# Last layer: the three-way bf16 split of the support matrix moved from the vector engine to tensor-engine subtraction in PSUM with scalar-engine copies

A Trainium2 kernel in raw Bass, reviewed for correctness before it was run.

## The reference

~~~python
import numpy as np
import jax
import jax.numpy as jnp
def _softmax(x, axis=-1):
    return jax.nn.softmax(x, axis=axis)
def _gelu(x):
    return jax.nn.gelu(x, approximate=True)
def _silu(x):
    return jax.nn.silu(x)
def _sigmoid(x):
    return jax.nn.sigmoid(x)
def _layernorm(x, axis=-1, eps=1e-05):
    m = jnp.mean(x, axis=axis, keepdims=True)
    v = jnp.var(x, axis=axis, keepdims=True)
    return (x - m) / jnp.sqrt(v + eps)
def _scatter_add(tgt, idx, src, axis=0):
    return tgt.at[idx].add(src)
def _segment_sum(src, seg, n):
    return jax.ops.segment_sum(src, seg, n)
kernel_name = 'mk_adj_resnorm_d4_adj_r2_c8e243'
def setup_inputs(seed: int=0):
    np.random.seed(seed)
    _w = jnp.asarray
    def _rec_inputs():
        import jax
        import jax.numpy as jnp
        _gk = jax.random.key(seed)
        x = -0.000929 + 1 * jax.random.normal(jax.random.fold_in(_gk, 1), (4096, 64), jnp.float32)
        _a = jax.random.bernoulli(jax.random.fold_in(_gk, 2), 0.000976562, (4096, 4096))
        _a = jnp.logical_or(_a, jnp.swapaxes(_a, -1, -2))
        _a = jnp.logical_or(_a, jnp.eye(4096, dtype=bool))
        _af = _a.astype(jnp.float32)
        _af = _af * jax.random.uniform(jax.random.fold_in(_gk, 3), (4096, 4096), jnp.float32, 0.05, 1)
        adj = _af
        return (x, adj)
    x, adj = _rec_inputs()
    def _L0_gnn_setup():
        import jax, jax.numpy as jnp
        import numpy as np
        N = 8192
        F_IN = 64
        F_OUT = 64
        key = jax.random.key(seed)
        k1, k2, k3 = jax.random.split(key, 3)
        inp = jax.random.normal(k1, (N, F_IN), dtype=jnp.float32)
        adj = jax.random.uniform(k2, (N, N), dtype=jnp.float32)
        limit = np.sqrt(6.0 / (F_IN + F_OUT)).astype(np.float32)
        W = jax.random.uniform(k3, (F_IN, F_OUT), dtype=jnp.float32, minval=-limit, maxval=limit)
        b = jnp.zeros((F_OUT,), dtype=jnp.float32)
        return {'input': inp, 'adj': adj, 'W': W, 'b': b}
    _L0_gnn_all = _L0_gnn_setup()
    _L0_gnn_in = {k: v for k, v in _L0_gnn_all.items() if k in ('W', 'b')}
    del _L0_gnn_all
    def _L1_gnn_setup():
        import jax, jax.numpy as jnp
        import numpy as np
        N = 8192
        D_IN = 64
        D_OUT = 64
        EDGE_P = 0.002
        key = jax.random.key(seed)
        kx, ka, kw = jax.random.split(key, 3)
        X = jax.random.normal(kx, (N, D_IN), dtype=jnp.float32)
        adj = (jax.random.uniform(ka, (N, N)) < EDGE_P).astype(jnp.float32)
        W = jax.random.normal(kw, (D_OUT, 2 * D_IN), dtype=jnp.float32) * (1.0 / np.sqrt(2 * D_IN))
        return {'X': X, 'adj': adj, 'W': W}
    _L1_gnn_all = _L1_gnn_setup()
    _L1_gnn_in = {k: v for k, v in _L1_gnn_all.items() if k in ('W',)}
    del _L1_gnn_all
    def _L2_gnn_setup():
        import jax, jax.numpy as jnp
        import numpy as np
        N = 2048
        D = 64
        NUM_LAYERS = 2
        THETA0 = 0.000244
        THETA_MAX = 0.0003
        LAM = 0.1
        TAU = 1.0
        EPS = 1e-06
        H_DENSITY = 0.005
        def _safe_norm(x, axis):
            return jnp.sqrt(jnp.maximum(jnp.sum(x * x, axis=axis), 1e-16))
        def _layer(x, H, W, Theta, Wq, bq, Wv, bv, iteration):
            scale = D ** (-0.5)
            theta_base = THETA0 + (1.0 - np.exp(-LAM * iteration)) * (THETA_MAX - THETA0)
            th_comp = theta_base
            th_edge = min(theta_base, 0.8)
            th_node = min(theta_base, 0.7)
            structural = _safe_norm(x @ W, axis=1)
            Q = x @ Wq + bq
            V = x @ Wv + bv
            edge_feat = H.T @ V
            att = Q @ edge_feat.T * scale * H
            att = jax.nn.softmax(att, axis=1)
            att_scores = att.mean(axis=0)
            importance = 0.5 * structural + 0.5 * att_scores
            comp_scores = jax.nn.softmax(importance / TAU)
            comp_mask = comp_scores >= th_comp
            x_comp = x * comp_mask[:, None]
            nrm = jnp.maximum(_safe_norm(x_comp, axis=1), 1e-08)
            xn = x_comp / nrm[:, None]
            cos = xn @ xn.T
            edge_scores = jax.nn.softmax(cos * H / TAU, axis=1)
            edge_mask = (edge_scores >= th_edge) & comp_mask[:, None]
            H_pruned = H * edge_mask
            connectivity = H_pruned.sum(axis=1)
            feat_mag = _safe_norm(x_comp, axis=1)
            node_scores = jax.nn.softmax(connectivity * feat_mag / TAU)
            connected = (H_pruned * edge_mask).sum(axis=1) > 0
            node_mask = (node_scores >= th_node) & connected
            x_final = x_comp * node_mask[:, None]
            vdeg = jnp.maximum(H_pruned.sum(axis=1), EPS)
            edeg = jnp.maximum(H_pruned.sum(axis=0), EPS)
            dv_isqrt = 1.0 / jnp.sqrt(vdeg)
            de_inv = 1.0 / edeg
            transformed = x_final @ W
            agg = H_pruned.T * dv_isqrt[None, :] @ transformed
            agg = agg * de_inv[:, None]
            msg = dv_isqrt[:, None] * (H_pruned @ agg)
            msg = msg @ Theta
            return jax.nn.relu(msg)
        key = jax.random.key(seed)
        ks = jax.random.split(key, 8)
        xav = 0.125
        X = jax.random.normal(ks[0], (N, D), jnp.float32) * 0.05
        W = jax.random.normal(ks[1], (D, D), jnp.float32) * xav
        Theta = jax.random.normal(ks[2], (D, D), jnp.float32) * xav
        Wq = jax.random.normal(ks[3], (D, D), jnp.float32) * xav
        bq = jnp.zeros((D,), jnp.float32)
        Wv = jax.random.normal(ks[4], (D, D), jnp.float32) * xav
        bv = jnp.zeros((D,), jnp.float32)
        H = (jax.random.uniform(ks[7], (N, N)) < H_DENSITY).astype(jnp.float32)
        return {'X': X, 'W': W, 'Theta': Theta, 'Wq': Wq, 'bq': bq, 'Wv': Wv, 'bv': bv, 'H': H}
    _L2_gnn_all = _L2_gnn_setup()
    _L2_gnn_in = {k: v for k, v in _L2_gnn_all.items() if k in ('W', 'Theta', 'Wq', 'bq', 'Wv', 'bv')}
    del _L2_gnn_all
    def _L3_gnn_setup():
        import jax, jax.numpy as jnp
        import numpy as np
        N, D_IN, D_OUT = (4096, 64, 64)
        MAX_NEIGH = 100
        DECAY = 0.5
        key = jax.random.key(seed)
        k1, k2, k3, k4 = jax.random.split(key, 4)
        stdv = 1.0 / np.sqrt(D_OUT)
        inputs = {'input': jax.random.normal(k1, (N, D_IN), dtype=jnp.float32), 'adj': jax.random.randint(k2, (N, N), 0, 2).astype(jnp.float32), 'weight': jax.random.uniform(k3, (D_IN, D_OUT), minval=-stdv, maxval=stdv, dtype=jnp.float32), 'bias': jax.random.uniform(k4, (D_OUT,), minval=-stdv, maxval=stdv, dtype=jnp.float32)}
        return inputs
    _L3_gnn_all = _L3_gnn_setup()
    _L3_gnn_in = {k: v for k, v in _L3_gnn_all.items() if k in ('weight', 'bias')}
    del _L3_gnn_all
    return {'x': x, 'adj': adj, 'L0_gnn_W': _L0_gnn_in['W'], 'L0_gnn_b': _L0_gnn_in['b'], 'L1_gnn_W': _L1_gnn_in['W'], 'L2_gnn_W': _L2_gnn_in['W'], 'L2_gnn_Theta': _L2_gnn_in['Theta'], 'L2_gnn_Wq': _L2_gnn_in['Wq'], 'L2_gnn_bq': _L2_gnn_in['bq'], 'L2_gnn_Wv': _L2_gnn_in['Wv'], 'L2_gnn_bv': _L2_gnn_in['bv'], 'L3_gnn_weight': _L3_gnn_in['weight'], 'L3_gnn_bias': _L3_gnn_in['bias']}
def reference(x, adj, L0_gnn_W, L0_gnn_b, L1_gnn_W, L2_gnn_W, L2_gnn_Theta, L2_gnn_Wq, L2_gnn_bq, L2_gnn_Wv, L2_gnn_bv, L3_gnn_weight, L3_gnn_bias):
    import jax
    import jax.numpy as jnp
    def _L0_gnn_ref(input, adj, W, b):
        import jax, jax.numpy as jnp
        import numpy as np
        N = 8192
        F_IN = 64
        F_OUT = 64
        h = input @ W
        out = adj @ h + b
        return out
    def _L1_gnn_ref(X, adj, W):
        import jax, jax.numpy as jnp
        import numpy as np
        N = 8192
        D_IN = 64
        D_OUT = 64
        EDGE_P = 0.002
        deg = jnp.sum(adj, axis=1, keepdims=True)
        nb_agg = adj @ X / jnp.maximum(deg, 1.0)
        X_cat = jnp.concatenate([X, nb_agg], axis=1)
        out = X_cat @ W.T
        return jax.nn.relu(out)
    def _L2_gnn_ref(X, W, Theta, Wq, bq, Wv, bv, H):
        import jax, jax.numpy as jnp
        import numpy as np
        N = 2048
        D = 64
        NUM_LAYERS = 2
        THETA0 = 0.000244
        THETA_MAX = 0.0003
        LAM = 0.1
        TAU = 1.0
        EPS = 1e-06
        H_DENSITY = 0.005
        def _safe_norm(x, axis):
            return jnp.sqrt(jnp.maximum(jnp.sum(x * x, axis=axis), 1e-16))
        def _layer(x, H, W, Theta, Wq, bq, Wv, bv, iteration):
            scale = D ** (-0.5)
            theta_base = THETA0 + (1.0 - np.exp(-LAM * iteration)) * (THETA_MAX - THETA0)
            th_comp = theta_base
            th_edge = min(theta_base, 0.8)
            th_node = min(theta_base, 0.7)
            structural = _safe_norm(x @ W, axis=1)
            Q = x @ Wq + bq
            V = x @ Wv + bv
            edge_feat = H.T @ V
            att = Q @ edge_feat.T * scale * H
            att = jax.nn.softmax(att, axis=1)
            att_scores = att.mean(axis=0)
            importance = 0.5 * structural + 0.5 * att_scores
            comp_scores = jax.nn.softmax(importance / TAU)
            comp_mask = comp_scores >= th_comp
            x_comp = x * comp_mask[:, None]
            nrm = jnp.maximum(_safe_norm(x_comp, axis=1), 1e-08)
            xn = x_comp / nrm[:, None]
            cos = xn @ xn.T
            edge_scores = jax.nn.softmax(cos * H / TAU, axis=1)
            edge_mask = (edge_scores >= th_edge) & comp_mask[:, None]
            H_pruned = H * edge_mask
            connectivity = H_pruned.sum(axis=1)
            feat_mag = _safe_norm(x_comp, axis=1)
            node_scores = jax.nn.softmax(connectivity * feat_mag / TAU)
            connected = (H_pruned * edge_mask).sum(axis=1) > 0
            node_mask = (node_scores >= th_node) & connected
            x_final = x_comp * node_mask[:, None]
            vdeg = jnp.maximum(H_pruned.sum(axis=1), EPS)
            edeg = jnp.maximum(H_pruned.sum(axis=0), EPS)
            dv_isqrt = 1.0 / jnp.sqrt(vdeg)
            de_inv = 1.0 / edeg
            transformed = x_final @ W
            agg = H_pruned.T * dv_isqrt[None, :] @ transformed
            agg = agg * de_inv[:, None]
            msg = dv_isqrt[:, None] * (H_pruned @ agg)
            msg = msg @ Theta
            return jax.nn.relu(msg)
        x = X
        for it in range(NUM_LAYERS):
            x = _layer(x, H, W, Theta, Wq, bq, Wv, bv, it)
        return x
    def _L3_gnn_ref(input, adj, weight, bias):
        import jax, jax.numpy as jnp
        import numpy as np
        N, D_IN, D_OUT = (4096, 64, 64)
        MAX_NEIGH = 100
        DECAY = 0.5
        support = input @ weight
        mask = (adj != 0).astype(support.dtype)
        rank = jnp.cumsum(mask, axis=1)
        deg = rank[:, -1:]
        k = jnp.minimum(deg, float(MAX_NEIGH))
        pos = rank - (deg - k)
        w = mask * jnp.where(pos > 0, DECAY ** (k - pos), 0.0)
        out = w @ support + bias
        return out
    x = _layernorm(x + _L0_gnn_ref(x, adj, L0_gnn_W, L0_gnn_b), axis=-1)
    x = _layernorm(x + _L1_gnn_ref(x, adj, L1_gnn_W), axis=-1)
    x = _layernorm(x + _L2_gnn_ref(x, L2_gnn_W, L2_gnn_Theta, L2_gnn_Wq, L2_gnn_bq, L2_gnn_Wv, L2_gnn_bv, adj), axis=-1)
    x = _layernorm(x + _L3_gnn_ref(x, adj, L3_gnn_weight, L3_gnn_bias), axis=-1)
    return x
_drawn_inputs = setup_inputs
def setup_inputs(seed=0):
    import zlib
    import numpy as np
    out = dict(_drawn_inputs(seed))
    spreads = {'L0_gnn_b': (0.0, 0.1), 'L2_gnn_bq': (0.0, 0.1), 'L2_gnn_bv': (0.0, 0.1)}
    factors = {}
    for name, (base, spread) in spreads.items():
        noise = np.random.default_rng([zlib.crc32(name.encode()), seed]).standard_normal(out[name].shape)
        drawn = base * np.exp(spread * noise) if base else spread * noise
        out[name] = jnp.asarray(drawn.astype(out[name].dtype))
    for name, factor in factors.items():
        out[name] = (out[name] * factor).astype(out[name].dtype)
    return out
~~~

## The kernel before

This version passed the check below.

Parts that the change does not touch are left out, as marked.

~~~python
import concourse.bass as bass
from concourse import mybir
from contextlib import ExitStack, contextmanager
import numpy as np
F32 = mybir.dt.float32
BF16 = mybir.dt.bfloat16
I32 = mybir.dt.int32
I16 = mybir.dt.int16
ALU = mybir.AluOpType
ACT = mybir.ActivationFunctionType
AX = mybir.AxisListType
P = 128
N = 4096
F = 64
NB = N // P
HALF = N // 2
HB = NB // 2
BANK = 512
LN_EPS = 1e-5
DEG_EPS = 1e-6
NORM_FLOOR = 1e-16
FEAT_FLOOR = 1e-8
NEG_HUGE = -3.0e38
REFUSE = 1.0e30
MAX_NEIGH = 100
ONE_EXPONENT = 2 ** 23
ONE_EXPONENT_B = 2 ** 7
THETAS = [0.000244 + (1.0 - float(np.exp(-0.1 * it))) * (0.0003 - 0.000244) for it in range(2)]
# ... lines 29 to 52 left out
def build(nc, d):
    ctx = ExitStack()
    with ctx:
        def sb(name, shape, dt=F32):
            return ctx.enter_context(nc.sbuf_tensor(name, shape, dt))
        ps = ctx.enter_context(nc.psum_tensor("ps", [P, 8, BANK], F32))
# ... lines 59 to 108 left out
        Hp = nc.dram_tensor("pruned", (NB, P, N), F32, kind="Internal").ap()
        starts_kept = nc.dram_tensor("row_starts", (P, N), BF16, kind="Internal").ap()
# ... lines 111 to 114 left out
        def phase(name, ahead=()):
            made = list(ahead)
            def sem(n):
                s = nc.alloc_semaphore(f"{name}_{n}")
# ... lines 119 to 124 left out
        def loads_ahead(name):
            return [nc.alloc_semaphore(f"{name}_row_block_loaded{s}") for s in range(8)]
# ... lines 127 to 180 left out
        QB = NB // 4
        TURN = (3, 2, 0, 1)
        def part(a, k):
            return a[:, QB * k:QB * k + QB]
        class LayerNorm:
# ... lines 186 to 189 left out
            def scalar(self, act, centred):
                for k in range(4):
                    act.wait_ge(self.centred, k + 1)
                    nc.scalar.activation(part(tmp, k), part(centred, k), ACT.Square).then_inc(self.squared, 1)
                self.root(act)
            def root(self, act):
# ... lines 196 to 233 left out
            def square_part(self, act, y, j):
                act.wait_ge(self.centred, j + 1)
                nc.scalar.activation(part(tmp, TURN[j]), part(y, TURN[j]), ACT.Square).then_inc(self.squared, 1)
            def variances(self, dve, do):
                for k in range(4):
# ... lines 239 to 254 left out
        def duplicate(pe, w, folded, k):
# ... lines 256 to 259 left out
            return last
        def take_duplicates(copy, dst, k, taken):
            for c in (2 * k, 2 * k + 1):
                for h in range(2):
                    last = copy(even_odd(dst)[:, h, 4 * c:4 * c + 4, :],
                                ps[:, 2 * (c % 2) + h, :].rearrange("p (m q) -> p m q", q=P))
            last.then_inc(taken, 1)
        def in_order(a, c):
            return a[:, BANK * c:BANK * c + BANK]
        def count_edges(v, src, first):
            if first:
                return v.tensor_scalar(tally, src, 0.0, None, ALU.not_equal)
            return v.scalar_tensor_tensor(out=tally, in0=src, scalar=0.0, in1=tally, op0=ALU.not_equal, op1=ALU.add)
        def edge_products(sem, src, v_done, with_starts=False):
            xw_ready, xw_taken, q_ready, q_taken = (sem(n) for n in ("xw_ready", "xw_taken", "q_ready", "q_taken"))
            norm_ready, root, chain = sem("norm_ready"), sem("root"), sem("edge_step")
# ... lines 276 to 356 left out
        def edge_pass(block, sem, src, begun):
# ... lines 358 to 366 left out
            def _(act):
                for k in range(4):
                    act.wait_ge(fold_ready, k + 1)
                    nc.scalar.copy(bank_of(curT, k), bank_of(fold4b, k)).then_inc(fold_taken, 1)
            @block.vector
            def _(dve):
# ... lines 373 to 405 left out
        def edge_block(n, src):
            for b in range(4):
                for h in range(2):
                    last = nc.tensor.matmul(ps[F * h:F * h + F, 4 + b, :], natural_block(moved, n),
                                            half_bank(src, b, h), start=n == 0, stop=n == NB - 1,
                                            skip_group_check=True)
            return last
        def natural_block(a, b):
            return a[:, bass.ds(b, 1), :].rearrange("p a f -> p (a f)")
        def take_rows(copy, base, groups, taken):
            for g in groups:
                copy(rows[32 * g:32 * g + 1, :], ps[32 * g:32 * g + 1, base:base + 2, :].rearrange("p a b -> p (a b)"))\
                    .then_inc(taken, 1)
        TILES = NB // 2
        def pair_half(half, pair):
# ... lines 421 to 438 left out
        def project_duo(srcT, w, p, bank):
            for c in range(8):
                last = nc.tensor.matmul(ps[:, bank + c // 4, P * (c % 4):P * (c % 4) + P],
                                        srcT[:, P * (8 * p + c):P * (8 * p + c) + P], w[:, :], start=True, stop=True)
            return last
        SLOTS = 8
        DUAL = range(TILES, TILES + TILES // 2)
        KEPT = range(TILES + TILES // 2, 2 * TILES)
        LAST = range(2 * TILES, 3 * TILES)
        LAG = 4
        ON_TENSOR = (*range(1, TILES, 2), *range(28, 32))
# ... lines 450 to 499 left out
        def front(block, sem):
# ... lines 501 to 516 left out
            edge_vector, edge_side, (first_starts, second_starts, roots), starts_stored = \
                edge_products(sem, res, (v_taken, 2), with_starts=True)
            features, query_first, query_second, count_first, count_second, fold_xn, nodes_first, nodes_second = \
                edge_side
# ... lines 521 to 578 left out
            def _(pe):
                def half_products(src, half, pair, stationary, bank, first, last_pair):
                    for e in range(2):
                        for b in range(2):
                            for h in range(2):
                                last = nc.tensor.matmul(ps[F * h:F * h + F, bank + b, :],
                                                        natural_block(stationary, 2 * pair + e),
                                                        half_bank(src[:, e, :], b, h), start=first and e == 0,
                                                        stop=last_pair and e == 1, skip_group_check=True)
                    return last
                def column_sums(src, half):
                    for e in range(2):
                        for c in range(4):
                            last = nc.tensor.matmul(ps[32 * c:32 * c + 1, 4 + half, :], ones[:, :],
                                                    bank_of(src[:, e, :], c), start=False, stop=False,
                                                    skip_group_check=True)
                    return last
                def spare_sums(half, last):
# ... lines 597 to 621 left out
                for half in range(2):
                    nc.tensor.matmul(ps[:, 4 + half, :], zeros_b[:, 0:P], zeros_b[:, :], start=True, stop=False,
                                     skip_group_check=True)
                def first_layer(x):
                    half, pair = tile(x)
# ... lines 627 to 688 left out
            def _(act):
# ... lines 690 to 692 left out
                def copy_residual(i, p):
                    act.wait_ge(first_norm.made, i + 1)
                    nc.scalar.copy(duo(res, p), duo(xw, p)).then_inc(res_copied, 1)
                def take_self(i, p):
                    act.wait_ge(self_folded, i + 1)
                    nc.scalar.copy(duo_columns(curT, p), duo_banks(6)).then_inc(self_fold_taken, 1)
                    act.wait_ge(self_ready, i + 1)
                    nc.scalar.copy(duo(cur, p), duo_nodes(6)).then_inc(self_taken, 1)
                def take_x_fold(i, p):
                    act.wait_ge(x_folded, i + 1)
                    nc.scalar.copy(duo_columns(curT, p), duo_banks(6 - 4 * p)).then_inc(x_fold_taken, 1)
                first_norm.square(act, 0, 1, duo_nodes(2))
                copy_residual(0, 1)
                first_norm.square(act, 1, 0, duo_nodes(0))
                act.wait_ge(spare_summed, 2)
                for half in range(2):
                    nc.scalar.copy(rows[:, BANK * half:BANK * half + BANK], ps[:, 4 + half, :]).then_inc(rows_taken, 1)
                copy_residual(1, 0)
                take_self(0, 1)
# ... lines 712 to 720 left out
            def _(dve):
# ... lines 722 to 736 left out
                do(v.tensor_copy(after_b[:, :], after[:, :]))
                do(v.tensor_scalar(neg_ident_b[:, :], ident[:, :], -1.0, None, ALU.mult))
                for h in range(2):
                    r = slice(F * h, F * h + F)
# ... lines 741 to 760 left out
                def residual(i, p):
                    flat = [duo(a, p).rearrange("p n f -> p (n f)") for a in (cur, res)]
                    dve.wait_ge(nb_ready, i + 1)
                    do(v.tensor_tensor(duo(tmp, p), duo_nodes(2 - 2 * p), per_node_duo(st["rdeg"], p), ALU.mult))
                    dve.wait_ge(self_taken, 2 - i)
                    do(v.tensor_tensor(duo(cur, p), duo(tmp, p), duo(cur, p), ALU.add))
                    dve.wait_ge(res_copied, 2)
                    do(v.scalar_tensor_tensor(out=flat[1], in0=flat[0], scalar=0.0, in1=flat[1],
                                              op0=ALU.max, op1=ALU.add))
                    do(v.reduce_sum(duo(st["mean"], p), duo(res, p), AX.X))
                    do(v.tensor_scalar(duo(st["mean"], p), duo(st["mean"], p), 1.0 / F, None, ALU.mult))
                    v.tensor_tensor(duo(res, p), duo(res, p), per_node_duo(st["mean"], p), ALU.subtract)\
                        .then_inc(second_norm.centred, 1)
                def take_values(i, p):
# ... lines 775 to 863 left out
        SOFT = ("part_max", "all_max", "bias_ready", "part_sum", "all_sum")
        SL3 = 3
        CHUNK = 2 * BANK
        NC = N // CHUNK
        held = [*(stream[:, s, :] for s in range(3)), spare_block, moved_block]
        prod = [stream[:, 3 + s, :] for s in range(3)]
        def score_products(pe, t, scores_ready, chunk_used, stationary, operands):
            for c in range(NC):
                if t.n == 0:
                    pe.wait_ge(*operands[c])
                slot = (NC * t.k + c) % SL3
                wait(pe, chunk_used, t.n * NC + (c - 2))
                rows_n = slice(P * t.block, P * t.block + P)
                for h in range(2):
                    last = nc.tensor.matmul(ps[:, 2 * slot + h, :], stationary[F * h:F * h + F, rows_n],
                                            bank_of(edgeT[F * h:F * h + F, :], c), start=True, stop=True)
                last.then_inc(scores_ready, 1)
        def column_sums_begin():
            for half in range(2):
                nc.tensor.matmul(ps[:, 6 + half, :], zeros_b[:, 0:P], zeros_b[:, :],
                                 start=True, stop=False, skip_group_check=True)
        def take_all_rows(copy, half):
            return copy(rows[:, BANK * half:BANK * half + BANK], ps[:, 6 + half, :])
        def add_column_sums(w, src):
            for half in range(2):
                for g in range(4):
                    last = nc.tensor.matmul(ps[32 * g:32 * g + 1, 6 + half, :], w, bank_of(src, 4 * half + g),
                                            start=False, stop=False, skip_group_check=True)
            return last
        def weighted_scores(dve, t, block_in, out, s, seen, scores_ready, chunk_used, max_ready, between=None):
            for c in range(NC):
                slot = (NC * t.k + c) % SL3
                if between and c == NC - 1:
                    between()
                dve.wait_ge(scores_ready, t.n * NC + (c + 1))
                dve.sem_inc(seen, 1)
                cols = slice(CHUNK * c, CHUNK * c + CHUNK)
                nc.vector.tensor_tensor_reduce(
                    out=out[:, cols], in0=ps[:, 2 * slot:2 * slot + 2, :].rearrange("p a b -> p (a b)"),
                    in1=block_in[:, cols], scale=1.0, scalar=NEG_HUGE, op0=ALU.mult, op1=ALU.max,
                    accum_out=mx4[:, s, c:c + 1]).then_inc(chunk_used, 1)
            dve.wait_ge(chunk_used, t.n * NC + NC)
            nc.vector.tensor_reduce(negmax[:, s:s + 1], mx4[:, s, :], AX.X, ALU.max, negate=True)\
                .then_inc(max_ready, 1)
        def exponentials(act, t, out, s, max_ready, exp_done):
            act.wait_ge(max_ready, t.n + 1)
            nc.scalar.activation(out, out, ACT.Exp, bias=negmax[:, s:s + 1],
                                 accum_out=zsum[:, s:s + 1]).then_inc(exp_done, 1)
        def last_layer(block, sem, next_ahead, norm, msg_taken):
            fold_ready, fold_taken, sup_ready, sup_taken = (
                sem(n) for n in ("last_fold_ready", "last_fold_taken", "support_ready", "support_taken"))
            chain = sem("last_step")
            decay_ready, cleaned, weighed, summed, sup_split = (
                sem(n) for n in ("decay_ready", "decay_cleaned", "edges_weighed", "unit_summed", "support_split"))
            acc_taken, out_made, out_stored = sem("acc_taken"), sem("out_made"), sem("out_stored")
            out_norm = LayerNorm(lambda n: sem("out_" + n))
            SL, QC = 6, 4
            units = 2 * NB
            loaded, starts_loaded = next_ahead[0:SL], next_ahead[SL]
            clean = q2[:, 0:HALF]
            weight = [q2[:, HALF:N].bitcast(BF16)[:, HALF * i:HALF * i + HALF] for i in range(2)]
            support = [stream[:, 5, :].bitcast(BF16)[:, HALF * i:HALF * i + HALF].rearrange("p (n f) -> p n f", f=F)
                       for i in range(3)]
            @block.sync
            def _(sp):
                for m in range(SL, NB):
                    sp.wait_ge(weighed, 2 * QC * (m - SL + 1))
                    sp.dma_start(two_half_blocks(m % SL), half_blocks(m)).then_inc(loaded[m % SL], 16)
                for k in range(4):
                    sp.wait_ge(out_made, k + 1)
                    sp.dma_start(part(d["out"], k), part(cur, k)).then_inc(out_stored, 16)
                sp.wait_ge(out_stored, 64)
            @block.scalar
            def _(act):
                def clean_unit(u):
                    for c in range(QC):
                        act.wait_ge(decay_ready, QC * u + c + 1)
                        nc.scalar.activation(bank_of(clean, c).bitcast(I32), ps[:, c, :].bitcast(I32), ACT.Relu,
                                             bias=less_one_exponent[:, :], scale=1.0).then_inc(cleaned, 1)
                def take_fold(j):
                    act.wait_ge(fold_ready, j + 1)
                    nc.scalar.copy(bank_of(curT, TURN[j]), ps[:, 4 + j, :]).then_inc(fold_taken, 1)
                def take_support(j):
                    act.wait_ge(sup_ready, j + 1)
                    nc.scalar.copy(part(support[0], TURN[j]), part(nat4b, j)).then_inc(sup_taken, 1)
                norm.square_part(act, res, 0)
                norm.square_part(act, res, 1)
                norm.pair_root(act, 0)
                clean_unit(0)
                take_fold(0)
                take_fold(1)
                take_support(0)
                norm.square_part(act, res, 2)
                take_support(1)
                norm.square_part(act, res, 3)
                for u in range(1, units):
                    clean_unit(u)
                    if u == 2:
                        norm.pair_root(act, 1)
                    if u in (4, 5):
                        take_fold(u - 2)
                    if u in (7, 8):
                        take_support(u - 5)
                out_norm.scalar(act, nat4)
            @block.vector
            def _(dve):
                v = nc.vector
                do = Chain(dve, chain)
                def split_support(j):
                    k = TURN[j]
                    dve.wait_ge(sup_taken, j + 1)
                    do(v.tensor_tensor(part(cur, k), part(nat4b, j), part(support[0], k), ALU.subtract))
                    do(v.tensor_copy(part(support[1], k), part(cur, k)))
                    v.tensor_tensor(part(support[2], k), part(cur, k), part(support[1], k), ALU.subtract)\
                        .then_inc(sup_split, 1)
                for u in range(units):
                    m = u // 2
                    if u % 2 == 0:
                        dve.wait_ge(loaded[m % SL], 16 * (m // SL + 1))
                    wait(dve, summed, u - 1)
                    edges = two_half_blocks(m % SL)[:, 1 - u % 2, :]
                    for c in range(QC):
                        dve.wait_ge(cleaned, QC * u + c + 1)
                        v.scalar_tensor_tensor(out=bank_of(weight[u % 2], c), in0=bank_of(edges, c), scalar=0.0,
                                               in1=bank_of(clean, c), op0=ALU.not_equal, op1=ALU.mult)\
                            .then_inc(weighed, 1)
                    if u == 0:
                        split_support(0)
                        split_support(1)
                    if u == 1:
                        norm.pair_variance(dve, do, 1)
                    if u == 2:
                        norm.pair_scale(dve, do, res, 1)
                    if u in (9, 10):
                        split_support(u - 7)
                dve.wait_ge(summed, units)
                for b in range(4):
                    c = slice(BANK * b, BANK * b + BANK)
                    v.scalar_tensor_tensor(out=accT[:, c], in0=fold4b[:, c], scalar=b3[:, :], in1=curT[:, c],
                                           op0=ALU.add, op1=ALU.add).then_inc(acc_taken, 1)
                out_norm.variances(dve, do)
                out_norm.scale(dve, do, cur, nat4, out_made)
            @block.tensor
            def _(pe):
                def begin(half):
                    for c in range(QC):
                        wait(pe, cleaned, half * QC * (NB - 1) + half * (c + 1))
                        for h in range(2):
                            last = nc.tensor.matmul(ps[F * h:F * h + F, c, :], ident_b[:, F * h:F * h + F],
                                                    bank_of(starts, QC * half + c), start=True, stop=False,
                                                    skip_group_check=True)
                        last.then_inc(decay_ready, 1)
                def halve(u, c):
                    pe.wait_ge(weighed, QC * u + c + 1)
                    if u % NB == NB - 1:
                        return
                    for h in range(2):
                        last = nc.tensor.matmul(ps[F * h:F * h + F, c, :], neg_ident_b[:, F * h:F * h + F],
                                                bank_of(weight[u % 2], c), start=False, stop=False,
                                                skip_group_check=True)
                    last.then_inc(decay_ready, 1)
                def add(u, q):
                    half, k = divmod(u, NB)
                    for i in range(3):
                        for h in range(2):
                            last = nc.tensor.matmul(ps[F * h:F * h + F, 4 + 2 * half + q, :],
                                                    natural_block(support[i], NB - 1 - k),
                                                    bank_of(weight[u % 2], 2 * q + h), start=k == 0 and i == 0,
                                                    stop=k == NB - 1 and i == 2, skip_group_check=True)
                    return last
                def fold_part(j):
                    pe.wait_ge(norm.scaled, j + 1)
                    for c in range(4 * TURN[j], 4 * TURN[j] + 4):
                        last = nc.tensor.transpose(ps[:, 4 + j, P * (c % 4):P * (c % 4) + P], pairs(res)[:, c, :],
                                                   ident[:, :])
                    last.then_inc(fold_ready, 1)
                def support_part(j):
                    pe.wait_ge(fold_taken, j + 1)
                    for c in range(4 * TURN[j], 4 * TURN[j] + 4):
                        last = nc.tensor.matmul(ps[:, 4 + j, P * (c % 4):P * (c % 4) + P], curT[:, P * c:P * c + P],
                                                w3[:, :], start=True, stop=True)
                    last.then_inc(sup_ready, 1)
                pe.wait_ge(starts_loaded, 16)
                pe.wait_ge(msg_taken, 4)
                begin(0)
                fold_part(0)
                fold_part(1)
                support_part(0)
                support_part(1)
                for u in range(units):
                    if u == NB:
                        begin(1)
                    if u in (3, 4):
                        fold_part(u - 1)
                    if u in (6, 7):
                        support_part(u - 4)
                    for q in range(2):
                        for h in range(2):
                            halve(u, 2 * q + h)
                        if q == 0 and u in (0, 16, 24):
                            pe.wait_ge(sup_split, {0: 2, 16: 4, 24: 4}[u])
                        last = add(u, q)
                    last.then_inc(summed, 1)
                pe.wait_ge(acc_taken, 4)
                project(nat4, accT, centre_w, out_norm.centred)
        def attend(block, sem, it, edges_summed, edge_place_free):
            last_it = it == 1
            HELD = 5
            loaded = [sem(f"block_loaded{s}") for s in range(HELD)]
            scores_ready, chunk_used, max_ready = sem("scores_ready"), sem("chunk_used"), sem("max_ready")
            seen = sem("scores_seen")
            exp_done, rz_ready, summed = sem("exp_done"), sem("rz_ready"), sem("block_summed")
            edge_low, edge_high = sem("edge_low_taken"), sem("edge_high_taken")
            seq = [*((28, 29, 26, 27) if last_it else (26, 27, 28, 29)), 30, 31, *range(26)]
            R, LEAD = 3, 8
            @block.vector
            def _(dve):
                for taken, value in (edges_summed, *edge_place_free):
                    dve.wait_ge(taken, value)
                for k in (0, 1):
                    nc.vector.tensor_copy(bank_of(edgeT, k), bank_of(fold4b, k)).then_inc(edge_low, 1)
            @block.scalar
            def _(act):
                for taken, value in (edges_summed, *edge_place_free):
                    act.wait_ge(taken, value)
                for k in (2, 3):
                    nc.scalar.copy(bank_of(edgeT, k), bank_of(fold4b, k)).then_inc(edge_high, 1)
            @block.sync
            def _(sp):
                sp.wait_ge(*edges_summed)
                for n in range(R, NB):
                    wait(sp, chunk_used, (n - (HELD - 1)) * NC)
                    sp.dma_start(held[n % HELD], adj_b[seq[n]]).then_inc(loaded[n % HELD], 16)
            @block.tensor
            def _(pe):
                def column_sum(t):
                    s = t.k % SL3
                    pe.wait_ge(rz_ready, t.n + 1)
                    add_column_sums(rz[:, s:s + 1], prod[s]).then_inc(summed, 1)
                def body(t):
                    score_products(pe, t, scores_ready, chunk_used, q2,
                                   ((edge_low, 1), (edge_low, 2), (edge_high, 1), (edge_high, 2)))
                    if t.n == 0:
                        column_sums_begin()
                    if t.n >= 2:
                        column_sum(t.back(2))
# ... lines 1110 to 1114 left out
            def _(dve):
# ... lines 1116 to 1119 left out
                def body(t):
                    if t.k >= R:
                        dve.wait_ge(loaded[t.k % HELD], 16 * (t.turn(HELD, R) + 1))
                    wait(dve, summed, t.n - 2)
                    weighted_scores(dve, t, held[t.k % HELD], prod[t.k % SL3], t.k % SL3, seen, scores_ready,
                                    chunk_used, max_ready,
# ... lines 1126 to 1130 left out
            def _(act):
                def body(t):
                    exponentials(act, t, prod[t.k % SL3], t.k % SL3, max_ready, exp_done)
                row_blocks(act, 3, LEAD, body, seq)
            return (scores_ready, NB * NC), (summed, NB)
        def prune_and_sum(block, sem, it, scores_done, sums_done):
            th = THETAS[it]
# ... lines 1138 to 1143 left out
            def _(act):
                act.wait_ge(*sums_done)
                take_all_rows(nc.scalar.copy, 1).then_inc(high_taken, 1)
                global_softmax_scalar(act, comp_sems)
            @block.gpsimd
# ... lines 1149 to 1151 left out
            def _(pe):
# ... lines 1153 to 1155 left out
                for c in range(HB):
                    for h in range(2):
                        b = 2 * c + h
                        last = nc.tensor.matmul(fold4b[F * h:F * h + F, P * c:P * c + P],
                                                comp_b[:, b:b + 1].to_broadcast([P, F]), ident_b[:, :],
                                                start=True, stop=True)
                    if c % 4 == 3:
                        last.then_inc(mask_ready, 1)
# ... lines 1164 to 1191 left out
            R = 5
# ... lines 1193 to 1200 left out
            def load_behind(m):
                return m - 6 if m < 9 else m - 5 if m < 24 else m - 4
            summed, rows_ready, deg_ready, inverse_ready, copies_ready, copies_taken = (
                sem(n) for n in ("block_summed", "edge_sums_taken", "edge_sums_ready", "edge_inverse_ready",
                                 "inverse_copied", "inverse_taken"))
# ... lines 1206 to 1285 left out
            def _(pe):
                def column_sum(t):
                    pe.wait_ge(pruned, t.n + 1)
                    add_column_sums(ones[:, :], product[product_of(t.n)]).then_inc(summed, 1)
                def body(t):
                    score_products(pe, t, scores_ready, chunk_used, x2,
# ... lines 1292 to 1302 left out
                def gather(x):
# ... lines 1304 to 1312 left out
                    for k in range(8):
                        h = k % 2
                        last = nc.tensor.matmul(ps[F * h:F * h + F, 4 + g % 2, :],
                                                natural_block(moved, first_row(c) + k), src[:, k, :],
                                                start=c == 0 and k < 2, stop=c == CH - 1 and k >= 6,
                                                skip_group_check=True)
                    last.then_inc(gathered, 1)
                def aggregate(g):
                    pe.wait_ge(aggT_taken, g + 1)
                    wait(pe, agg_scaled, 16 * g)
                    for b in range(16):
                        for q in range(4):
                            last = nc.tensor.matmul(
                                ps[32 * q:32 * q + 32, 6 + b // 8, F * (b % 8):F * (b % 8) + F],
                                aggT[g % 2][:, 32 * b:32 * b + 32], both_w[:, 0:F], start=True, stop=True)
                        if b % 8 == 7:
                            last.then_inc(agg_turned, 1)
                def scatter(g):
                    pe.wait_ge(turned, CH * g + CH)
                    for b in range(16):
                        if b % 4 == 0:
                            pe.wait_ge(agg_scaled, 16 * g + b + 4)
                        for h in range(2):
                            src = turned_pair[(2 * g + h) % 3].rearrange("p (n b r) -> p n b r", n=16, r=32)
                            for q in range(4):
                                r = slice(32 * q, 32 * q + 32)
                                last = nc.tensor.matmul(ps[F * h:F * h + F, q, :], agg[g % 2][r, b, :],
                                                        src[r, :, b, :], start=g == 0 and b == 0,
                                                        stop=g == groups - 1 and b == 15, skip_group_check=True)
                    last.then_inc(scattered, 1)
                for g in range(groups):
# ... lines 1344 to 1347 left out
                    if g == 0:
                        pe.wait_ge(inverse_ready, 1)
                        for q in range(4):
                            for o in range(4):
                                last = nc.tensor.matmul(
                                    ps[32 * o:32 * o + 32, 5, P + NB * q:P + NB * q + NB],
                                    ident[:, 32 * q:32 * q + 32], st["var"][:, :], start=True, stop=True)
                        last.then_inc(copies_ready, 1)
                    aggregate(g)
                scatter(groups - 1)
                pe.wait_ge(msg_taken, 4)
                for pair in ((24, 16), (0, 8)) if last_it else ((0, 8), (24, 16)):
                    for k in range(8):
                        for n in pair:
                            h, m = divmod(place(n + k), 16)
                            at = 8 * TURN.index(n // 8) + k if last_it else n + k
                            last = nc.tensor.matmul(nat4b[:, at, :], accT[F * h:F * h + F, P * m:P * m + P],
                                                    theta[F * h:F * h + F, :], start=True, stop=True)
                    last.then_inc(out_ready, 1)
            @block.vector
            def _(dve):
# ... lines 1369 to 1382 left out
                def body(t):
# ... lines 1384 to 1390 left out
                    if tenants:
                        dve.wait_ge(summed, tenants[-1] + 1)
                    weighted_scores(dve, t, buffer(t), product[s], t.n % 4, seen, scores_ready, chunk_used,
                                    max_ready, (lambda: threshold(t.back(1))) if t.n >= 1 else None)
# ... lines 1395 to 1406 left out
            def _(act):
                global_softmax_scalar(act, node_sems)
                act.wait_ge(deg_floor, 1)
                nc.scalar.activation(st["dv"][:, :], st["dv"][:, :], ACT.Sqrt).then_inc(deg_root, 1)
                act.wait_ge(summed, NB)
                for half in range(2):
                    take_all_rows(nc.scalar.copy, half).then_inc(rows_ready, 1)
                for g in range(groups):
                    act.wait_ge(gathered, CH * g + CH)
                    nc.scalar.copy(aggT[g % 2], ps[:, 4 + g % 2, :]).then_inc(aggT_taken, 1)
                    if g == 0:
                        act.wait_ge(copies_ready, 1)
                        nc.scalar.copy(inverse[:, :, :], ps[:, 5, P:2 * P].rearrange("p (q a) -> p a q", q=4))\
                            .then_inc(copies_taken, 1)
                        act.wait_ge(copies_taken, 1)
# ... lines 1422 to 1429 left out
                for q in (0, 1):
                    nc.scalar.copy(by_place[:, q], ps[:, q, :].rearrange("p (m r) -> p m r", r=32))                            .then_inc(msg_taken, 1)
            @block.gpsimd
            def _(pool):
                global_softmax_pool(pool, node_sems)
            @block.vector
            def _(dve):
# ... lines 1437 to 1463 left out
                for c in range(CH):
                    k = first_row(c) // QB
                    v.tensor_tensor(part(moved, k), part(xw, k), per_node_part(st["node"], k), ALU.mult)\
                        .then_inc(moved_ready, 1)
                dve.wait_ge(deg_ready, 1)
# ... lines 1469 to 1475 left out
                def message(i, k):
                    dve.wait_ge(out_ready, i // 2 + 1)
                    return v.scalar_tensor_tensor(out=part(cur, k), in0=part(nat4b, i if last_it else k), scalar=0.0,
                                                  in1=per_node_part(st["dv"], k), op0=ALU.max, op1=ALU.mult)
                if not last_it:
                    for i, k in enumerate((0, 1, 3, 2)):
                        message(i, k).then_inc(out_taken, 1)
                    return
                for i, k in enumerate(TURN):
                    do(message(i, k))
                    do(v.tensor_tensor(part(res, k), part(res, k), part(cur, k), ALU.add))
                    if i == 2:
                        norm.pair_scale(dve, do, res, 0)
# ... lines 1489 to 1500 left out
        with phase("second_pass", next_ahead) as (block, sem):
            edges_summed = edge_pass(block, sem, cur, next_ahead)
            scores_done, sums_done = attend(block, of_stage(sem, "attend"), 1, edges_summed, ())
            prune_and_sum(block, of_stage(sem, "prune"), 1, scores_done, sums_done)
def kernel(**inputs):
    import numpy as np
    import concourse.bacc as bacc
    from concourse.bass_utils import run_bass_kernel_spmd as run
    nc = bacc.Bacc("TRN2", target_bir_lowering=False, num_devices=1)
    adj = np.asarray(inputs["adj"])
    x = np.asarray(inputs["x"])
# ... lines 1512 to 1522 left out
    d = {n: nc.dram_tensor(f"in_{n}", a.shape, F32, kind="ExternalInput").ap() for n, a in arrays.items()}
    d["out"] = nc.dram_tensor("out", (P, NB, F), F32, kind="ExternalOutput").ap()
# ... lines 1525 to 1528 left out
~~~

## The change

The last layer multiplies edge weights by a support matrix held as three bf16 pieces, so that the products keep near-fp32 accuracy. The change takes the split off the busy vector engine. After the scalar engine copies the first bf16 piece out of PSUM, the tensor engine subtracts that piece in place with a negated-identity matmul, and the scalar engine copies the remainder as the second piece; the same step repeats for the third. Parts 2 and 3 of the support are spread over units 8 to 12, ahead of their first use at unit 16.

~~~diff
--- before.py
+++ after.py
@@ -912,10 +912,12 @@
         def last_layer(block, sem, next_ahead, norm, msg_taken):
             fold_ready, fold_taken, sup_ready, sup_taken = (
                 sem(n) for n in ("last_fold_ready", "last_fold_taken", "support_ready", "support_taken"))
             chain = sem("last_step")
-            decay_ready, cleaned, weighed, summed, sup_split = (
-                sem(n) for n in ("decay_ready", "decay_cleaned", "edges_weighed", "unit_summed", "support_split"))
+            decay_ready, cleaned, weighed, summed = (
+                sem(n) for n in ("decay_ready", "decay_cleaned", "edges_weighed", "unit_summed"))
+            second_rest, second_taken, third_rest, third_taken = (
+                sem(n) for n in ("second_rest", "second_part_taken", "third_rest", "third_part_taken"))
             acc_taken, out_made, out_stored = sem("acc_taken"), sem("out_made"), sem("out_stored")
             out_norm = LayerNorm(lambda n: sem("out_" + n))
             SL, QC = 6, 4
             units = 2 * NB
@@ -945,17 +947,27 @@
                     nc.scalar.copy(bank_of(curT, TURN[j]), ps[:, 4 + j, :]).then_inc(fold_taken, 1)
                 def take_support(j):
                     act.wait_ge(sup_ready, j + 1)
                     nc.scalar.copy(part(support[0], TURN[j]), part(nat4b, j)).then_inc(sup_taken, 1)
+                def take_second(j):
+                    act.wait_ge(second_rest, j + 1)
+                    nc.scalar.copy(part(support[1], TURN[j]), part(nat4b, j)).then_inc(second_taken, 1)
+                def take_third(j):
+                    act.wait_ge(third_rest, j + 1)
+                    nc.scalar.copy(part(support[2], TURN[j]), part(nat4b, j)).then_inc(third_taken, 1)
                 norm.square_part(act, res, 0)
                 norm.square_part(act, res, 1)
                 norm.pair_root(act, 0)
                 clean_unit(0)
                 take_fold(0)
                 take_fold(1)
                 take_support(0)
+                take_support(1)
+                take_second(0)
+                take_second(1)
+                take_third(0)
+                take_third(1)
                 norm.square_part(act, res, 2)
-                take_support(1)
                 norm.square_part(act, res, 3)
                 for u in range(1, units):
                     clean_unit(u)
                     if u == 2:
@@ -963,20 +975,17 @@
                     if u in (4, 5):
                         take_fold(u - 2)
                     if u in (7, 8):
                         take_support(u - 5)
+                    if u in (9, 10):
+                        take_second(u - 7)
+                    if u in (11, 12):
+                        take_third(u - 9)
                 out_norm.scalar(act, nat4)
             @block.vector
             def _(dve):
                 v = nc.vector
                 do = Chain(dve, chain)
-                def split_support(j):
-                    k = TURN[j]
-                    dve.wait_ge(sup_taken, j + 1)
-                    do(v.tensor_tensor(part(cur, k), part(nat4b, j), part(support[0], k), ALU.subtract))
-                    do(v.tensor_copy(part(support[1], k), part(cur, k)))
-                    v.tensor_tensor(part(support[2], k), part(cur, k), part(support[1], k), ALU.subtract)\
-                        .then_inc(sup_split, 1)
                 for u in range(units):
                     m = u // 2
                     if u % 2 == 0:
                         dve.wait_ge(loaded[m % SL], 16 * (m // SL + 1))
@@ -986,17 +995,12 @@
                         dve.wait_ge(cleaned, QC * u + c + 1)
                         v.scalar_tensor_tensor(out=bank_of(weight[u % 2], c), in0=bank_of(edges, c), scalar=0.0,
                                                in1=bank_of(clean, c), op0=ALU.not_equal, op1=ALU.mult)\
                             .then_inc(weighed, 1)
-                    if u == 0:
-                        split_support(0)
-                        split_support(1)
                     if u == 1:
                         norm.pair_variance(dve, do, 1)
                     if u == 2:
                         norm.pair_scale(dve, do, res, 1)
-                    if u in (9, 10):
-                        split_support(u - 7)
                 dve.wait_ge(summed, units)
                 for b in range(4):
                     c = slice(BANK * b, BANK * b + BANK)
                     v.scalar_tensor_tensor(out=accT[:, c], in0=fold4b[:, c], scalar=b3[:, :], in1=curT[:, c],
@@ -1042,27 +1046,40 @@
                     for c in range(4 * TURN[j], 4 * TURN[j] + 4):
                         last = nc.tensor.matmul(ps[:, 4 + j, P * (c % 4):P * (c % 4) + P], curT[:, P * c:P * c + P],
                                                 w3[:, :], start=True, stop=True)
                     last.then_inc(sup_ready, 1)
+                def take_off(i, taken, rest, j):
+                    pe.wait_ge(taken, j + 1)
+                    nc.tensor.matmul(ps[:, 4 + j, :], neg_ident_b[:, :],
+                                     part(support[i], TURN[j]).rearrange("p n f -> p (n f)"), start=False, stop=True,
+                                     skip_group_check=True).then_inc(rest, 1)
                 pe.wait_ge(starts_loaded, 16)
                 pe.wait_ge(msg_taken, 4)
                 begin(0)
                 fold_part(0)
                 fold_part(1)
                 support_part(0)
                 support_part(1)
+                for j in range(2):
+                    take_off(0, sup_taken, second_rest, j)
+                for j in range(2):
+                    take_off(1, second_taken, third_rest, j)
                 for u in range(units):
                     if u == NB:
                         begin(1)
                     if u in (3, 4):
                         fold_part(u - 1)
                     if u in (6, 7):
                         support_part(u - 4)
+                    if u in (8, 9):
+                        take_off(0, sup_taken, second_rest, u - 6)
+                    if u in (10, 11):
+                        take_off(1, second_taken, third_rest, u - 8)
                     for q in range(2):
                         for h in range(2):
                             halve(u, 2 * q + h)
                         if q == 0 and u in (0, 16, 24):
-                            pe.wait_ge(sup_split, {0: 2, 16: 4, 24: 4}[u])
+                            pe.wait_ge(third_taken, {0: 2, 16: 4, 24: 4}[u])
                         last = add(u, q)
                     last.then_inc(summed, 1)
                 pe.wait_ge(acc_taken, 4)
                 project(nat4, accT, centre_w, out_norm.centred)
~~~

## The check

The check is the build for the chip, then a run in the instruction-level simulator with its race detector on. The run must end, and the outputs must be finite and agree with the reference within bounds. The ways it can end:

A. it passes
B. a data race: two accesses to the same memory (SBUF, PSUM or DRAM) that nothing orders, a PSUM bank conflict among them
C. a semaphore race: a wait that different increments can meet, or an increment or clear that is not ordered with a wait and can change what the wait sees
D. deadlock or hang: instructions wait on each other for ever, whether the build finds the cycle, the simulator stops, or the run times out
E. NaN or inf turns up in an output or on the way
F. wrong values: finite, but they differ from the reference by more than the check allows
G. a read of memory that was never written or still holds another tile's data, or an access out of bounds
H. the build refuses the kernel: no space, an operand or instruction that the hardware rules do not allow, or a check of the builder such as low-precision accumulation
I. the chip stops the program with an error

## The review, before the run

**Written-bits of banks 4 to 7 (greatest risk).** `take_off` relies on accumulation: `nc.tensor.matmul(ps[:, 4 + j, :], neg_ident_b[:, :], ..., start=False, stop=True, ...)` must add −support[0] to the fp32 support in that bank. Whether it adds or overwrites depends on the written-bits that `support_part` leaves.

`support_part` fills one bank with four matmuls. Each writes 128 columns at `P * (c % 4)`, and each has `start=True, stop=True`. The Trainium skill's PSUM page says a starting matmul clears the bits of the whole 2 KiB bank over the quadrants it writes, keeps the data, and sets bits only for its own columns. All four write all 128 partitions. After the fourth, only columns 384 to 511 have bits set. Columns 0 to 383 hold correct data with clear bits.

That was harmless before, because nothing accumulated there afterwards. Now it matters:
- In columns 0 to 383, the first `take_off` overwrites, so PSUM becomes −s0. It also sets all 512 columns' bits.
- `take_second` copies support[1] = −s0, which is exact in bf16.
- The second `take_off` now accumulates: −s0 + s0 = 0, so support[2] = 0.
- The three pieces sum to s0 − s0 + 0 = 0.

In columns 384 to 511 the split is right. Each bank holds eight node blocks of 64 columns, so six of eight vanish: 24 of 32 blocks contribute nothing to `add`. Support entries have a standard deviation near 0.58 beside unit-scale rows, and the latest edge of a row has weight 1. About three quarters of the rows lose their dominant term before the last layer norm. The values are finite but far off.

`skip_group_check=True` on `take_off` silences the group check. Starting only at `c % 4 == 0` would leave all the bits set.

**Order on banks 4 to 7.** ACT reads, then PE subtracts behind `pe.wait_ge(taken, j + 1)`. ACT reads again behind `second_rest` or `third_rest`. `add(0, 0)` restarts bank 4, and bank 5 follows, after `third_taken` ≥ 2. Banks 6 and 7 restart at u = 32, after the wait for 4 at u = 16. No engine touches a bank unordered.

**Semaphore counts.** Each new semaphore has one producer, four increments in j order, and waits for j + 1, or for 2 and 4 on `third_taken`. The final values are 4. Safe.

**Deadlock.** ACT's early sequence (support 0 and 1, second, third) needs only PE's matching early sequence, which needs `norm.scaled` ≥ 2. The remaining squares come afterwards and nothing earlier depends on them.
- PE at u = 8 needs `sup_taken` 3, made after `clean_unit(7)`, which needs `halve(6)`.
- PE at u = 9 needs 4, after `clean_unit(8)`, which needs `halve(7)`.
- PE at u = 10 and 11 needs `second_taken` 3 and 4, after `clean_unit(9)` and `clean_unit(10)`, which need `halve(8)` and `halve(9)`.
- ACT's third copies at u = 11 and 12 need PE's u = 10 and 11.

There is no cycle.

**Which part is used when.** `natural_block(support[i], NB - 1 - k)` walks parts 3, 2, 1, 0. Units 0 to 15 need j = 0 and 1; unit 16 needs j = 3 and unit 24 needs j = 2. The waits {2, 4, 4} cover this.

**SBUF.** ACT now writes support[1] and support[2] beside support[0], after `sup_ready`, which follows `norm.scaled`. The three bf16 pieces take 6144 of the 8192 places in `stream[:, 5, :]`. `cur` loses a temporary use only.

**Shapes and dtypes.** Both `take_off` operands are bf16: 128×128 stationary and 128×512 moving, with an output of one bank. Legal. With bits set, fp32 subtraction in PSUM would reproduce the old split.

**Least trust:** `take_off` with `start=False` on a bank filled by four separate `start=True` matmuls.

A 7%, B 2%, C 1%, D 2%, E 1%, F 84%, G 1%, H 2%, I 0%

Forecast: F.

## The result

The version gave wrong values.

~~~text
output 0 (4096, 64): relative error 4.729e-01 (under 2e-2 is asked for); farthest at (3621, 56): 2.0779778957366943 for -0.37441590428352356
~~~

## The repair

A later version passed the same check. Against the failing version:

~~~diff
--- before.py
+++ after.py
@@ -1039,19 +1039,19 @@
                     pe.wait_ge(norm.scaled, j + 1)
                     for c in range(4 * TURN[j], 4 * TURN[j] + 4):
                         last = nc.tensor.transpose(ps[:, 4 + j, P * (c % 4):P * (c % 4) + P], pairs(res)[:, c, :],
                                                    ident[:, :])
                     last.then_inc(fold_ready, 1)
                 def support_part(j):
                     pe.wait_ge(fold_taken, j + 1)
                     for c in range(4 * TURN[j], 4 * TURN[j] + 4):
                         last = nc.tensor.matmul(ps[:, 4 + j, P * (c % 4):P * (c % 4) + P], curT[:, P * c:P * c + P],
-                                                w3[:, :], start=True, stop=True)
+                                                w3[:, :], start=c % 4 == 0, stop=True, skip_group_check=True)
                     last.then_inc(sup_ready, 1)
                 def take_off(i, taken, rest, j):
                     pe.wait_ge(taken, j + 1)
                     nc.tensor.matmul(ps[:, 4 + j, :], neg_ident_b[:, :],
                                      part(support[i], TURN[j]).rearrange("p n f -> p (n f)"), start=False, stop=True,
                                      skip_group_check=True).then_inc(rest, 1)
                 pe.wait_ge(starts_loaded, 16)
                 pe.wait_ge(msg_taken, 4)
                 begin(0)
~~~

## Why

**The fault.** `support_part` fills one PSUM bank with four matmuls, each 128 columns wide and each with `start=True, stop=True`. The new `take_off` then accumulates over the whole bank with `start=False`. A starting matmul clears the written-bits of the entire bank over the quadrants it writes, then sets bits only for its own columns. The data elsewhere stays in place.

For one bank the events run as follows.

1. `support_part` writes columns 0–127, 128–255, 256–383 and 384–511 in turn. After the fourth matmul all 512 columns hold the right fp32 support S, but only columns 384–511 have their bits set.
2. `take_support` copies S to `support[0]`, giving s0 = bf16(S). This is right in every column.
3. The first `take_off` adds −s0. Where bits are set, PSUM becomes S − s0. In columns 0–383 the bits are clear, so it overwrites: PSUM becomes −s0. All bits are now set.
4. `take_second` stores −s0 as `support[1]` for those columns.
5. The second `take_off` accumulates everywhere, so columns 0–383 become −s0 + s0 = 0, and `support[2]` is 0.

`add` sums the products of the three pieces. For columns 0–383 the pieces total s0 − s0 + 0 = 0. Each bank holds eight 64-column node blocks, so six of eight vanish, or 24 of 32 over the four parts.

**The size of the error.** Support entries have variance about 64 × 0.125²/3 = 0.333. The squared decay weights sum to about 1.333, so the message variance is about 0.444 beside a row of variance 1. Keeping a quarter of the message leaves 0.111. The correlation of the right and wrong normalized rows is then about √(1.111/1.444) = 0.877, which gives a relative difference of about √(2 − 2 × 0.877) ≈ 0.50. The tool reports 4.729e-01. This treats the lost blocks as a random three quarters and the error as a ratio of norms, which the message does not define.

**The repair.** The line is `start=c % 4 == 0, stop=True, skip_group_check=True` in `support_part`. The first `c` of each part is a multiple of four, so only that matmul clears the bank. The next three find their bits clear, overwrite, and set their own bits. All 512 columns then have set bits, and both `take_off` calls subtract.

The one remaining start is needed. The same bank held the transposes of `fold_part` before, and a support matmul that found their bits set would add to that data.

This cures the fault: the stored pieces change, and no bound or comparison is loosened. The `skip_group_check=True` added beside it does not alter the arithmetic. Whether the check would refuse the line without it is not shown (not run).

**What has no part in it.** The new semaphores, the scalar engine's reordered copies, the unit numbers 8 to 12, and the waits on `third_taken` are unchanged by the repair, and the repaired version passed. `take_off` itself is also unchanged, though its accumulation is what made the clear bits matter.

**Not settled.** No intermediate PSUM contents are shown, so the steps above rest on the code, the written-bits rule and the effect of the repair. Why row 3621 is the farthest is not settled, because the layout lines are left out.

## On a chip

It would do the same harm on a chip: most of the support matrix would cancel, and the kernel would return wrong numbers with no error. This rests on the PSUM page of the Trainium skill, which gives the whole-bank clearing of bits, and the overwrite where a bit is clear, as measured on trn2. No run on a chip is shown.

## The review in hindsight

The review found the fault and chose the right letter. The deciding step was not to stop at `take_off`, but to go back to the untouched producer: "After the fourth, only columns 384 to 511 have bits set. Columns 0 to 383 hold correct data with clear bits." From there it carried the values through all three pieces to a sum of zero, which showed that the error could not be a mere loss of precision.

It also named the working change, "Starting only at `c % 4 == 0` would leave all the bits set", and that is the start condition of the repair.

Its size estimate stayed in words ("far off"). The same inputs carried one step further give about 0.50, near the reported 4.729e-01, and would have made the forecast firmer. Its checks of semaphore counts and deadlock agree with the repaired run, which kept those lines and passed.

## What to carry to other kernels

When a change adds an accumulating matmul (`start=False`) onto a PSUM bank, go back to every matmul that filled that bank and work out which columns, in each 32-partition quadrant, still have their written-bits set. Several starting matmuls over the same quadrants of one bank, in disjoint columns, leave correct data but bits set only in the last one's columns, so code that was right while the bank was only read becomes wrong once something accumulates there. Check that in each bank and quadrant the first matmul of the fill starts, that no later one starts before the accumulation ends, and that the later ones write other columns or are meant to add. Treat `skip_group_check=True` as a sign that this count must be done by hand.
